# A change to a kernel

A Trainium2 kernel in Tile for eight cores. Each change is traced through the code before it is run; then its result is given, and at the end why.

## The reference

~~~python
import numpy as np
import jax
import jax.numpy as jnp
def _softmax(x, axis=-1):
    return jax.nn.softmax(x, axis=axis)
def _gelu(x):
    return jax.nn.gelu(x, approximate=True)
def _silu(x):
    return jax.nn.silu(x)
def _sigmoid(x):
    return jax.nn.sigmoid(x)
def _layernorm(x, axis=-1, eps=1e-05):
    m = jnp.mean(x, axis=axis, keepdims=True)
    v = jnp.var(x, axis=axis, keepdims=True)
    return (x - m) / jnp.sqrt(v + eps)
def _scatter_add(tgt, idx, src, axis=0):
    return tgt.at[idx].add(src)
def _segment_sum(src, seg, n):
    return jax.ops.segment_sum(src, seg, n)
kernel_name = 'mk_rec_standalone_d1_rec_r8_120f6f'
def setup_float32(seed: int=0):
    np.random.seed(seed)
    _w = jnp.asarray
    def _rec_inputs():
        import jax
        import jax.numpy as jnp
        _rk = jax.random.key(0)
        r_x = -0.000611745 + 1.00059 * jax.random.normal(jax.random.fold_in(_rk, 1), (2048, 39, 16), jnp.float32)
        return r_x
    r_x = _rec_inputs()
    def _L0_rec_setup():
        import jax, jax.numpy as jnp
        import numpy as np
        key = jax.random.key(0)
        k1, k2, k3 = jax.random.split(key, 3)
        B, M, D = (512, 39, 16)
        H = [128, 128]
        x = jax.random.normal(k1, (B, M, D), dtype=jnp.float32)
        W0 = jax.random.normal(k2, (1, M * M, H[0]), dtype=jnp.float32) * 0.05
        W1 = jax.random.normal(k3, (1, M * H[0], H[1]), dtype=jnp.float32) * 0.05
        return {'x': x, 'W0': W0, 'W1': W1}
    _L0_rec_all = _L0_rec_setup()
    _L0_rec_in = {k: v for k, v in _L0_rec_all.items() if k in ('W0', 'W1')}
    del _L0_rec_all
    return {'r_x': r_x, 'L0_rec_W0': _L0_rec_in['W0'], 'L0_rec_W1': _L0_rec_in['W1']}
def reference_float32(r_x, L0_rec_W0, L0_rec_W1):
    import jax
    import jax.numpy as jnp
    def _L0_rec_ref(x, W0, W1):
        import jax, jax.numpy as jnp
        import numpy as np
        m = x.shape[1]
        x0 = x
        xk = x
        outs = []
        for W in (W0, W1):
            Hk = xk.shape[1]
            Hn = W.shape[-1]
            Wr = W.reshape(m, Hk, Hn)
            xk = jnp.einsum('bid,bjd,ijh->bhd', x0, xk, Wr)
            outs.append(xk)
        result = jnp.concatenate(outs, axis=1)
        return jnp.sum(result, axis=-1)
    y = _L0_rec_ref(r_x, L0_rec_W0, L0_rec_W1)
    return y
_drawn_inputs = setup_float32
def setup_float32(seed=0):
    import zlib
    import numpy as np
    out = dict(_drawn_inputs(seed))
    spreads = {}
    factors = {}
    for name, (base, spread) in spreads.items():
        noise = np.random.default_rng([zlib.crc32(name.encode()), seed]).standard_normal(out[name].shape)
        drawn = base * np.exp(spread * noise) if base else spread * noise
        out[name] = jnp.asarray(drawn.astype(out[name].dtype))
    for name, factor in factors.items():
        out[name] = (out[name] * factor).astype(out[name].dtype)
    return out
def setup_inputs():
    return {k: jnp.asarray(v).astype(jnp.bfloat16) for k, v in setup_float32(0).items()}
def reference(**inputs):
    out = reference_float32(**{k: v.astype(jnp.float32) for k, v in inputs.items()})
    return jax.tree.map(lambda v: v.astype(jnp.bfloat16), out)
~~~

## The kernel

This version passes the check below.

~~~python
import numpy as np
import ml_dtypes
import concourse.bass as bass
from concourse import mybir
from concourse.replica_groups import get_cc_xor_peer_info
M = 39
SH = [(0, 0, 0), (1, 10, 19), (3, 18, 33), (16, 22, 28), (0, 7, None)]
PAIRS = [(0, 1), (0, 2), (1, 2), (0, 3), (1, 3), (2, 3), (0, 4)]
def input_shard_spec():
    return {"r_x": (("core_a", "core_b", "hbm"), None, None)}
def _consts():
    sel = np.zeros((128, 5, 128), np.float32)
    for v in range(5):
        for k in range(3):
            if SH[v][k] is None:
                continue
            for i in range(M):
                src = (i + SH[v][k]) % M
                sel[src, v, k * M + i] = 1
                sel[64 + src, v, k * M + i] = 1
    e39 = np.zeros((128, M), np.float32)
    for i in range(M):
        e39[i, i] = 1
    ident = np.eye(128, dtype=np.float32)
    mask = np.zeros((128, 2), np.float32)
    for p in range(128):
        mask[p, (p // 16) % 2] = 1
    blob = np.concatenate([sel.reshape(128, 640), e39, ident, np.zeros((128, 1), np.float32)], axis=1)
    idx = np.zeros((117, 14), np.uint32)
    for t, (u, v) in enumerate(PAIRS):
        for k in range(3):
            for i in range(M):
                if SH[v][k] is None or SH[u][k] is None:
                    continue
                p = (i + SH[u][k]) % M
                q = (i + SH[v][k]) % M
                idx[k * M + i, 2 * t] = p * M + q
                idx[k * M + i, 2 * t + 1] = q * M + p
    return blob.astype(ml_dtypes.bfloat16), idx, mask
def kernel(tc, ins, outs):
    nc = tc.nc
    with tc.manual_schedule():
        _body(tc, nc, ins, outs)
def _body(tc, nc, ins, outs):
    bf = mybir.dt.bfloat16
    f32 = mybir.dt.float32
    x, W0, W1, out = ins["r_x"], ins["L0_rec_W0"], ins["L0_rec_W1"], outs[0]
    blob, idxn, maskn = _consts()
    NB = blob.shape[1]
    cb = nc.inline_tensor(blob, name="cblob")
    ci = nc.inline_tensor(idxn, name="cidx")
    cm = nc.inline_tensor(maskn, name="cmask")
    KR = [117, 117, 117, 117, 117, 117, 78]
    TA = [0, 1, 2, 3, 4, 6, 5]
    TB = [1, 2, 3, 0, 4, 6, 5]
    POOLB = [0, 5]
    HWT = [1, 3, 6]
    A = nc.scalar.copy
    V = nc.vector.tensor_copy
    TT = ("T0", "T1", "T2", "T3")
    LL = ("L0", "L1", "L2", "L3")
    GI = ((0, 14), (14, 27), (27, 40))
    with tc.sbuf_pool(name="sb", bufs=1) as sb, tc.psum_pool(name="ps", bufs=1) as pp, \
            tc.tile_pool(name="dr", bufs=1, space=bass.MemoryType.DRAM) as dr:
        xsA = [sb.tile([128, 64, 16], bf, name=f"xsA{g}") for g in range(2)]
        xsB = sb.tile([M, 128, 16], bf, name="xsB")
        xd = dr.tile([2 * M, 2048], bf, name="xd")
        cb0 = sb.tile([128, 256], bf, name="cb0")
        cb1 = sb.tile([128, NB - 256], bf, name="cb1")
        cit = sb.tile([128, 14], mybir.dt.uint32, name="cit")
        cmt = sb.tile([128, 2], f32, name="cmt")
        w0g = [sb.tile([128, 2, 128], bf, name=f"w0g{t}") for t in range(7)]
        w0s = [sb.tile([128, 128], bf, name=f"w0s{t}") for t in range(7)]
        w1 = [sb.tile([128, 13, 128], bf, name=f"w1_{p}") for p in range(3)]
        recv = [sb.tile([128, 8, 256], bf, name=f"recv{h}") for h in range(2)]
        ot = [sb.tile([128, 256], bf, name=f"ot{h}") for h in range(2)]
        warm = sb.tile([128, 512], bf, name="warm")
        XR = [117, 117, 117, 117, 78]
        XA = [[sb.tile([128, 1024], bf, name=f"xA{v}g{g}") for g in range(2)] for v in range(5)]
        XB = [sb.tile([128, 2048], bf, name=f"xB{v}") for v in range(5)]
        Z = [[sb.tile([128, 2048], bf, name=f"z{t}h{h}") for t in range(7)] for h in range(2)]
        x1 = [[sb.tile([128, 4, 128], bf, name=f"x1h{h}k{k}") for k in range(4)] for h in range(2)]
        xb = [sb.tile([128, 16, 2, 40], bf, name=f"xb{h}") for h in range(2)]
        gs = [[sb.tile([128, b - a, 128], bf, name=f"gs{h}_{a}") for a, b in GI] for h in range(2)]
        def xtile(h, v, m):
            if h == 0:
                return XA[v][m // 8][:, (m % 8) * 128:(m % 8 + 1) * 128]
            return XB[v][:, m * 128:(m + 1) * 128]
        def load_xA(g):
            nc.sync.dma_start(out=xsA[g][64 * g:64 * g + M], in_=x[64 * g:64 * g + 64, :, :].rearrange("b i d -> i b d"))
        W0v = W0[0]
        def segs(t):
            for k, s in enumerate(SH[PAIRS[t][1]]):
                if s is None:
                    continue
                n = M - s
                nc.sync.dma_start(out=w0g[t][k * M:k * M + n], in_=bass.AP(W0v.tensor, W0v.offset + s * 128, [[40 * 128, n], [38 * s * 128, 2], [1, 128]]))
                if s:
                    nc.sync.dma_start(out=w0g[t][k * M + n:(k + 1) * M], in_=bass.AP(W0v.tensor, W0v.offset + n * 128, [[40 * 128, s], [38 * n * 128, 2], [1, 128]]))
        def xbload(v):
            nk = 3 if v < 4 else 2
            s0 = SH[v][0]
            st = SH[v][1] - SH[v][0]
            a = xd[:]
            nc.sync.dma_start(out=XB[v][0:nk * M], in_=bass.AP(a.tensor, a.offset + s0 * 2048, [[st * 2048, nk], [2048, M], [1, 2048]]))
        load_xA(0)
        nc.scalar.dma_start(out=cit[0:117], in_=ci[:, :])
        nc.scalar.dma_start(out=cb0[:], in_=cb[:, 0:256])
        load_xA(1)
        nc.sync.dma_start(out=cb1[:], in_=cb[:, 256:NB])
        nc.sync.dma_start(out=xsB[:], in_=x[128:256, :, :].rearrange("b i d -> i b d"))
        nc.sync.dma_start(out=cmt[:], in_=cm[:, :])
        segs(1)
        for k in range(2):
            nc.sync.dma_start(out=xd[k * M:(k + 1) * M], in_=xsB.rearrange("p b d -> p (b d)"))
        segs(3)
        xbload(2)
        xbload(3)
        segs(6)
        xbload(4)
        for p in range(3):
            nc.sync.dma_start(out=w1[p][:], in_=W1[0, 13 * 128 * p:13 * 128 * (p + 1)].rearrange("(i j) h -> j i h", j=128))
        nc.vector.memset(warm[:], 0.0)
        for t in range(7):
            if t in HWT:
                continue
            for o in range(2):
                nc.gpsimd.indirect_dma_start(
                    out=w0g[t][0:117, o, :], out_offset=None, in_=W0[0],
                    in_offset=bass.IndirectOffsetOnAxis(ap=cit[0:117, 2 * t + o:2 * t + o + 1], axis=0))
        for h in range(2):
            for s in range(2):
                nc.gpsimd.tensor_copy(xb[h][:, :, s, 39:40], cmt[:, s:s + 1].unsqueeze(1).to_broadcast([128, 16, 1]))
        e39 = cb1[:, 384:423]
        ident = cb1[:, 423:551]
        def selw(v):
            return cb0[:, v * 128:(v + 1) * 128] if v < 2 else cb1[:, (v - 2) * 128:(v - 1) * 128]
        def bank(tag, nm):
            return pp.tile([128, 512], f32, name=nm, tag=tag)
        ring = [0]
        def selA(v, c):
            g, n = c // 2, c % 2
            pt = bank(TT[ring[0] % 4], f"psA{v}{c}")
            ring[0] += 1
            nc.tensor.matmul(pt[:], lhsT=selw(v)[64 * g:64 * g + M], rhs=xsA[g][64 * g:64 * g + M, 32 * n:32 * n + 32, :].rearrange("p b d -> p (b d)"), start=True, stop=True)
            return XA[v][g][0:XR[v], n * 512:(n + 1) * 512], pt[0:XR[v]]
        def selB(v, c):
            pt = bank(TT[ring[0] % 4], f"psB{v}{c}")
            ring[0] += 1
            nc.tensor.matmul(pt[:], lhsT=selw(v)[0:M], rhs=xsB[:, 32 * c:32 * c + 32, :].rearrange("p b d -> p (b d)"), start=True, stop=True)
            return XB[v][0:XR[v], c * 512:(c + 1) * 512], pt[0:XR[v]]
        def zmul(h, t, eng):
            u, v = PAIRS[t]
            r = KR[t]
            if h == 0:
                for g in range(2):
                    eng.tensor_mul(Z[h][t][0:r, g * 1024:(g + 1) * 1024], XA[u][g][0:r], XA[v][g][0:r])
            else:
                eng.tensor_mul(Z[h][t][0:r], XB[u][0:r], XB[v][0:r])
        def w0add(t):
            r = KR[t]
            nc.vector.tensor_add(w0s[t][0:r], w0g[t][0:r, 0], w0g[t][0:r, 1])
            if t == 6:
                nc.vector.tensor_scalar_mul(w0s[6][0:M], w0s[6][0:M], 0.5)
        def l1(h, pl, t):
            r = KR[t]
            T = (TA, TB)[h]
            for m in range(16):
                nc.tensor.matmul(pl[m // 4][:, (m % 4) * 128:(m % 4 + 1) * 128], lhsT=Z[h][t][0:r, m * 128:(m + 1) * 128], rhs=w0s[t][0:r],
                                 start=(t == T[0] and m % 4 == 0), stop=(t == T[-1]), skip_group_check=True)
        def x1ev(h, pl):
            for k in range(4):
                (A if k % 2 == 0 else V)(x1[h][k].rearrange("p a b -> p (a b)"), pl[k][:])
        def xt(h, tags):
            px = [bank(tags[k], f"px{h}{k}") for k in range(2)]
            for m in range(16):
                nc.tensor.matmul(px[m // 8][:, (m % 8) * M:(m % 8 + 1) * M], lhsT=xtile(h, 0, m)[0:117], rhs=e39[0:117], start=True, stop=True)
            for k in range(2):
                for s in range(2):
                    nc.scalar.mul(xb[h][:, 8 * k:8 * k + 8, s, 0:M], px[k][:, 0:312].rearrange("p (m i) -> p m i", i=M), cmt[:, s:s + 1])
        def gpass(h, k, tags, engs):
            i0, i1 = GI[k]
            ni = i1 - i0
            w = 2 * ni
            pg = [bank(tags[q], f"pg{h}{k}{q}") for q in range(4)]
            for m in range(16):
                for q in range(4):
                    nc.tensor.matmul(pg[q][:, m * w:(m + 1) * w], lhsT=x1[h][m // 4][32 * q:32 * q + 32, m % 4],
                                     rhs=xb[h][32 * q:32 * q + 32, m, :, i0:i1], start=True, stop=True)
            gv = gs[h][k].rearrange("p i (m q s) -> p q m s i", q=4, s=2)
            for q in range(4):
                engs[q](gv[:, q], pg[q][:, 0:32 * ni].rearrange("p (m s i) -> p m s i", s=2, i=ni))
        def w1mm(h, po, i0, i1):
            for i in range(i0, i1):
                k = [k for k in range(3) if GI[k][0] <= i < GI[k][1]][0]
                lhs = gs[h][k][:, i - GI[k][0]]
                if i < M:
                    nc.tensor.matmul(po[:, 128:256], lhsT=lhs, rhs=w1[i // 13][:, i % 13], start=(i == 0), stop=(i == M - 1), skip_group_check=True)
                else:
                    nc.tensor.matmul(po[:, 0:128], lhsT=lhs, rhs=ident, start=False, stop=True, skip_group_check=True)
        pw = bank("L0", "pw")
        def dummy(n):
            for _ in range(n):
                nc.tensor.matmul(pw[:], lhsT=warm[:, 0:128], rhs=warm[:], start=True, stop=True)
        dummy(6)
        for g in range(2):
            evs = [(selA(0, 2 * g), selA(1, 2 * g)), (selA(0, 2 * g + 1), selA(1, 2 * g + 1))]
            for e0, e1 in evs:
                A(*e0)
                V(*e1)
        for c in range(4):
            A(*selA(2, c))
            dummy(1)
        zmul(0, 0, nc.vector)
        w0add(0)
        plA = [bank(t, f"plA{t}") for t in LL]
        l1(0, plA, 0)
        zmul(0, 1, nc.vector)
        w0add(1)
        for c in range(4):
            A(*selA(3, c))
        l1(0, plA, 1)
        zmul(0, 2, nc.vector)
        w0add(2)
        for c in range(4):
            A(*selA(4, c))
        l1(0, plA, 2)
        for c in range(4):
            A(*selB(0, c))
        zmul(0, 3, nc.vector)
        w0add(3)
        l1(0, plA, 3)
        for c in range(4):
            A(*selB(1, c))
        zmul(0, 5, nc.gpsimd)
        zmul(0, 4, nc.vector)
        w0add(4)
        l1(0, plA, 4)
        xt(0, TT[0:2])
        zmul(0, 6, nc.vector)
        w0add(6)
        w0add(5)
        l1(0, plA, 6)
        l1(0, plA, 5)
        xt(1, TT[2:4])
        for t in POOLB:
            zmul(1, t, nc.gpsimd)
        zmul(1, TB[0], nc.vector)
        x1ev(0, plA)
        plB = [bank(t, f"plB{t}") for t in TT]
        for k, t in enumerate(TB):
            if k and t not in POOLB:
                zmul(1, t, nc.vector)
            l1(1, plB, t)
            if 1 <= k <= 3:
                gpass(0, k - 1, LL, (A, A, A, A))
        x1ev(1, plB)
        poA = bank("L0", "poA")
        w1mm(0, poA, 0, 20)
        gpass(1, 0, TT, (A, V, A, V))
        w1mm(0, poA, 20, 40)
        V(ot[0][:], poA[:, 0:256])
        gpass(1, 1, LL, (A, V, A, V))
        gpass(1, 2, TT, (A, V, A, V))
        poB = bank("L0", "poB")
        w1mm(1, poB, 0, 40)
        V(ot[1][:], poB[:, 0:256])
        ov = out[:, :].rearrange("(r h p) f -> h p r f", r=8, h=2)
        with tc.collective(replica_groups=[list(range(8))], shared_outs=[recv[0][:], recv[1][:]], sems=2) as cc:
            for arm in tc.SwitchCoreId([mybir.EngineType.Pool, mybir.EngineType.SP], n=128):
                r = arm.logical % 8
                if r == 0:
                    cc.wait_entry_barrier(synchronizes=[recv[0][:], recv[1][:]])
                    for h in range(2):
                        nc.sync.dma_start(out=ov[h, :, 0], in_=ot[h][:])
                        cc.wait_inc(cc.sems[h], 7 * 8, acquire=[recv[h][:]])
                        nc.sync.dma_start(out=ov[h, :, 1:8], in_=recv[h][:, 1:8])
                else:
                    pi = get_cc_xor_peer_info(arm.logical, r, node_id_4=arm.node_id_4)
                    mask, n = 0, 0
                    for bit in range(16):
                        if (pi.peer_dma_mask >> bit) & 1 and n < 8:
                            mask |= 1 << bit
                            n += 1
                    for h in range(2):
                        cc.remote_dma(recv[h][:, r], ot[h][:], remote_sem=cc.sems[h], pid=pi.peer_pid, routing_id=pi.peer_routing_id, dma_engine_mask=mask)
~~~

## The check

Each version is built for the chip and then run in the instruction-level simulator with its race detector on. The run must end, and the outputs must be finite and agree with the reference within bounds. A version can fail by a data race, a semaphore race, a deadlock, NaN or inf, wrong values, a read of memory that it has not written, or a refusal by the build. The simulator fills memory that was never written with NaN and refuses most reads of bytes that still belong to an earlier tile. Tile gives a tile its slot at its first write; tiles of one tag take their slots in the order in which the code first writes them, while other ready work may be reordered; a deadlock over slots is found when the kernel is built.

## Change 1, to the kernel above

~~~diff
--- before.py
+++ after.py
@@ -51,15 +51,15 @@
     ci = nc.inline_tensor(idxn, name="cidx")
     cm = nc.inline_tensor(maskn, name="cmask")
     KR = [117, 117, 117, 117, 117, 117, 78]
-    TA = [0, 1, 2, 3, 4, 6, 5]
-    TB = [1, 2, 3, 0, 4, 6, 5]
-    POOLB = [0, 5]
+    TA = [0, 1, 2, 3, 4, 5, 6]
+    TB = [1, 2, 5, 3, 4, 6, 0]
+    POOLB = [5, 0]
     HWT = [1, 3, 6]
     A = nc.scalar.copy
     V = nc.vector.tensor_copy
     TT = ("T0", "T1", "T2", "T3")
     LL = ("L0", "L1", "L2", "L3")
-    GI = ((0, 14), (14, 27), (27, 40))
+    GI = ((0, 16), (16, 30), (30, 40))
     with tc.sbuf_pool(name="sb", bufs=1) as sb, tc.psum_pool(name="ps", bufs=1) as pp, \
             tc.tile_pool(name="dr", bufs=1, space=bass.MemoryType.DRAM) as dr:
         xsA = [sb.tile([128, 64, 16], bf, name=f"xsA{g}") for g in range(2)]
@@ -75,6 +75,7 @@
         recv = [sb.tile([128, 8, 256], bf, name=f"recv{h}") for h in range(2)]
         ot = [sb.tile([128, 256], bf, name=f"ot{h}") for h in range(2)]
         warm = sb.tile([128, 512], bf, name="warm")
+        scr = sb.tile([128, 8], bf, name="scr")
         XR = [117, 117, 117, 117, 78]
         XA = [[sb.tile([128, 1024], bf, name=f"xA{v}g{g}") for g in range(2)] for v in range(5)]
         XB = [sb.tile([128, 2048], bf, name=f"xB{v}") for v in range(5)]
@@ -103,9 +104,9 @@
             st = SH[v][1] - SH[v][0]
             a = xd[:]
             nc.sync.dma_start(out=XB[v][0:nk * M], in_=bass.AP(a.tensor, a.offset + s0 * 2048, [[st * 2048, nk], [2048, M], [1, 2048]]))
+        nc.sync.dma_start(out=cb0[:], in_=cb[:, 0:256])
         load_xA(0)
-        nc.scalar.dma_start(out=cit[0:117], in_=ci[:, :])
-        nc.scalar.dma_start(out=cb0[:], in_=cb[:, 0:256])
+        nc.sync.dma_start(out=cit[0:117], in_=ci[:, :])
         load_xA(1)
         nc.sync.dma_start(out=cb1[:], in_=cb[:, 256:NB])
         nc.sync.dma_start(out=xsB[:], in_=x[128:256, :, :].rearrange("b i d -> i b d"))
@@ -121,6 +122,7 @@
         for p in range(3):
             nc.sync.dma_start(out=w1[p][:], in_=W1[0, 13 * 128 * p:13 * 128 * (p + 1)].rearrange("(i j) h -> j i h", j=128))
         nc.vector.memset(warm[:], 0.0)
+        nc.scalar.copy(scr[:], warm[:, 0:8])
         for t in range(7):
             if t in HWT:
                 continue
@@ -137,16 +139,13 @@
             return cb0[:, v * 128:(v + 1) * 128] if v < 2 else cb1[:, (v - 2) * 128:(v - 1) * 128]
         def bank(tag, nm):
             return pp.tile([128, 512], f32, name=nm, tag=tag)
-        ring = [0]
-        def selA(v, c):
+        def selA(v, c, tag):
             g, n = c // 2, c % 2
-            pt = bank(TT[ring[0] % 4], f"psA{v}{c}")
-            ring[0] += 1
+            pt = bank(tag, f"psA{v}{c}")
             nc.tensor.matmul(pt[:], lhsT=selw(v)[64 * g:64 * g + M], rhs=xsA[g][64 * g:64 * g + M, 32 * n:32 * n + 32, :].rearrange("p b d -> p (b d)"), start=True, stop=True)
             return XA[v][g][0:XR[v], n * 512:(n + 1) * 512], pt[0:XR[v]]
-        def selB(v, c):
-            pt = bank(TT[ring[0] % 4], f"psB{v}{c}")
-            ring[0] += 1
+        def selB(v, c, tag):
+            pt = bank(tag, f"psB{v}{c}")
             nc.tensor.matmul(pt[:], lhsT=selw(v)[0:M], rhs=xsB[:, 32 * c:32 * c + 32, :].rearrange("p b d -> p (b d)"), start=True, stop=True)
             return XB[v][0:XR[v], c * 512:(c + 1) * 512], pt[0:XR[v]]
         def zmul(h, t, eng):
@@ -198,73 +197,76 @@
                     nc.tensor.matmul(po[:, 128:256], lhsT=lhs, rhs=w1[i // 13][:, i % 13], start=(i == 0), stop=(i == M - 1), skip_group_check=True)
                 else:
                     nc.tensor.matmul(po[:, 0:128], lhsT=lhs, rhs=ident, start=False, stop=True, skip_group_check=True)
-        pw = bank("L0", "pw")
-        def dummy(n):
-            for _ in range(n):
-                nc.tensor.matmul(pw[:], lhsT=warm[:, 0:128], rhs=warm[:], start=True, stop=True)
-        dummy(6)
-        for g in range(2):
-            evs = [(selA(0, 2 * g), selA(1, 2 * g)), (selA(0, 2 * g + 1), selA(1, 2 * g + 1))]
-            for e0, e1 in evs:
-                A(*e0)
-                V(*e1)
+        pw = bank("L3", "pw")
+        for _ in range(7):
+            nc.tensor.matmul(pw[:], lhsT=warm[:, 0:128], rhs=warm[:], start=True, stop=True)
+        ev = {}
+        for (v, c, tag) in ((0, 0, "T0"), (1, 0, "T1"), (0, 1, "T2"), (0, 2, "L0"), (1, 1, "T3"), (1, 2, "L1"), (0, 3, "L2"), (1, 3, "L3")):
+            ev[v, c] = selA(v, c, tag)
         for c in range(4):
-            A(*selA(2, c))
-            dummy(1)
+            A(*ev[0, c])
+            V(*ev[1, c])
+        CO = (0, 2, 1, 3)
+        def selsA(v, tags):
+            es = [selA(v, CO[k], tags[k]) for k in range(4)]
+            for e in es:
+                A(*e)
+        def selsB(v, tags):
+            es = [selB(v, k, tags[k]) for k in range(4)]
+            for e in es:
+                A(*e)
+        selsA(2, TT)
+        selsA(3, LL)
         zmul(0, 0, nc.vector)
         w0add(0)
-        plA = [bank(t, f"plA{t}") for t in LL]
+        plA = [bank(t, f"plA{t}") for t in TT]
         l1(0, plA, 0)
         zmul(0, 1, nc.vector)
         w0add(1)
-        for c in range(4):
-            A(*selA(3, c))
+        selsA(4, LL)
         l1(0, plA, 1)
         zmul(0, 2, nc.vector)
         w0add(2)
-        for c in range(4):
-            A(*selA(4, c))
+        selsB(0, LL)
         l1(0, plA, 2)
-        for c in range(4):
-            A(*selB(0, c))
         zmul(0, 3, nc.vector)
         w0add(3)
+        zmul(0, 5, nc.gpsimd)
         l1(0, plA, 3)
-        for c in range(4):
-            A(*selB(1, c))
-        zmul(0, 5, nc.gpsimd)
+        selsB(1, LL)
         zmul(0, 4, nc.vector)
         w0add(4)
+        xt(0, LL[0:2])
         l1(0, plA, 4)
-        xt(0, TT[0:2])
         zmul(0, 6, nc.vector)
         w0add(6)
         w0add(5)
+        xt(1, LL[2:4])
+        l1(0, plA, 5)
         l1(0, plA, 6)
-        l1(0, plA, 5)
-        xt(1, TT[2:4])
         for t in POOLB:
             zmul(1, t, nc.gpsimd)
         zmul(1, TB[0], nc.vector)
         x1ev(0, plA)
-        plB = [bank(t, f"plB{t}") for t in TT]
+        plB = [bank(t, f"plB{t}") for t in LL]
         for k, t in enumerate(TB):
             if k and t not in POOLB:
                 zmul(1, t, nc.vector)
             l1(1, plB, t)
             if 1 <= k <= 3:
-                gpass(0, k - 1, LL, (A, A, A, A))
+                gpass(0, k - 1, TT, (A, A, A, A))
         x1ev(1, plB)
-        poA = bank("L0", "poA")
-        w1mm(0, poA, 0, 20)
-        gpass(1, 0, TT, (A, V, A, V))
-        w1mm(0, poA, 20, 40)
+        poA = bank("T0", "poA")
+        w1mm(0, poA, 0, 30)
+        gpass(1, 0, LL, (A, V, A, V))
+        w1mm(0, poA, 30, 40)
         V(ot[0][:], poA[:, 0:256])
-        gpass(1, 1, LL, (A, V, A, V))
-        gpass(1, 2, TT, (A, V, A, V))
+        gpass(1, 1, TT, (A, V, A, V))
         poB = bank("L0", "poB")
-        w1mm(1, poB, 0, 40)
-        V(ot[1][:], poB[:, 0:256])
+        w1mm(1, poB, 0, 16)
+        gpass(1, 2, ("T0", "L1", "L2", "L3"), (A, V, A, V))
+        w1mm(1, poB, 16, 40)
+        A(ot[1][:], poB[:, 0:256])
         ov = out[:, :].rearrange("(r h p) f -> h p r f", r=8, h=2)
         with tc.collective(replica_groups=[list(range(8))], shared_outs=[recv[0][:], recv[1][:]], sems=2) as cc:
             for arm in tc.SwitchCoreId([mybir.EngineType.Pool, mybir.EngineType.SP], n=128):
~~~

### Trace

1. Diff, in order.
 - `TA`, `TB`, `POOLB`: order of layer-1 terms, and so the start and stop flags.
 - `GI` widths go from 14/13/13 to 16/14/10: `gs` shapes and columns of the `pg` banks.
 - `scr`, a new [128, 8] bf16 tile, and `nc.scalar.copy(scr[:], warm[:, 0:8])`.
 - `cb0` and `cit` loads move to the sync queue; `cb0` goes first.
 - `selA`/`selB` take a tag; `ring` goes. `pw` moves from L0 to L3, with 7 dummy matmuls and no later ones.
 - The first eight selections use all eight banks; then `selsA`/`selsB`, with `CO`.
 - `plA` moves to T, `plB` to L; `xt` to L; `gpass(0)` to T; `gpass(1)` to L, T, then T0/L1/L2/L3; `poA` to T0, `poB` stays L0.
 - `w1mm` splits become 0–30/30–40 and 0–16/16–40; the `ot[1]` copy moves to scalar.

2. Term orders. The `l1(0, plA, t)` calls run 0,1,2,3,4,5,6, matching `TA`. Start comes from `t == T[0] and m % 4 == 0`: for t=0, m=0,4,8,12 each clear a different bank. m=1,2,3 find clear bits and overwrite; later terms add. This is the idiom in the Trainium skill's PSUM page: `first_mm` only on the first matmul in the bank, groups on disjoint columns. Stop falls on t=6, whose K=78; outputs still cover 128 partitions. For h=1 the loop itself runs over `TB`, so start is t=1 and stop is t=0, each term once.

3. Does every Z operand exist before its l1? For h=0: t=0 needs XA0, XA1; t=1 and 2 need XA2; t=3 and 4 need XA3; t=5 needs XA2, XA3; t=6 needs XA4. `selsA(2)`, `selsA(3)`, and `selsA(4)` all precede the zmul that uses them. `zmul(0, 5, nc.gpsimd)` now precedes `l1(0, plA, 3)` and follows `selsA(3, LL)`. For h=1, `zmul(1, TB[0])` writes t=1; the loop writes t=2,3,4,6; Pool writes t=5 and t=0 before the loop. All seven have one writer. XB0 and XB1 come from `selsB`, XB2 to XB4 from unchanged `xbload` lines. Each `w0add(t)` stands before `l1(0, plA, t)`, including 6 then 5.

4. Does the wider `GI` overflow a bank? k=0: ni=16, w=32, m=15 writes columns 480 to 512, and the read is `0:32 * ni` = 0:512. That is exactly 512 fp32, one 2 KiB bank. k=1: w=28, end 448. k=2: w=20, end 320. Each evacuation reads just what was written. The `gs` slices hold 16+14+10=40 columns, as before in total; names `gs0_0`, `gs0_16`, `gs0_30` differ. In `w1mm`, i=15 maps to k=0 slot 15, i=16 to k=1 slot 0, i=30 to k=2 slot 0, i=39 to slot 9. The last xb column, 39, is written by Pool and lies in (30, 40). Weight indices `w1[i // 13][:, i % 13]` do not depend on GI.

5. `scr`: warm is memset whole on vector, and the new ScalarE copy reads 8 columns of it after that line; Tile makes the dependence. Nobody reads scr. SBUF growth is 16 bytes before padding, so no sum is needed. An SBUF to SBUF copy is legal on ScalarE.

6. Moved loads: `cb0` and `cit` are fully written where read (cit rows 0:117; cb0 all). Completion order on the queue is not FIFO, but each is its own tile with its own tracked dependence, and the gathers read `cit[0:117, ...]`. The transfers are plain, with no cast, legal on SP.

7. First eight selections. Tags T0,T1,T2,L0,T3,L1,L2,L3 are distinct, so holding all eight before the first evacuation needs eight banks, and eight exist. Can L3 stick on `pw`? Its only accessors are the seven matmuls earlier on TensorE, so it frees. The keys cover v=0,1 and c=0..3, and the loop `A(*ev[0, c])`, `V(*ev[1, c])` drains each once. Those A and V instructions wait only on matmuls already issued.

8. Slot walk over T: eight selections; `selsA(2, TT)` after drains; plA (held from l1(0,0) to x1ev(0)); `gpass(0, 0..2, TT)`; poA; `gpass(1, 1, TT)`; one T0 for `gpass(1, 2)`. Is any T tile requested while plA is open? `selsA(4)`, `selsB(0)`, `selsB(1)` and both xt calls use L. No.

9. Over L: pw/selections; `selsA(3)`, `selsA(4)`, `selsB(0)`, `selsB(1)`, each four tags drained by A before the next set; xt(0) on L0,L1; xt(1) on L2,L3; plB; `gpass(1, 0, LL)`; poB on L0; `gpass(1, 2)` on L1,L2,L3. While plB is open (l1(1,1) to x1ev(1)), the interleaved gpass uses T only. x1ev(0) is written before the first gpass.

10. Tail: is T0 contended? poA takes T0, its 30 matmuls, then `gpass(1, 0, LL)`, then the last 10, then `V(ot[0]...)`; only then `gpass(1, 1, TT)`. poB opens on L0 after gpass(1,0) drained; `w1mm(1, poB, 0, 16)` reads gs[1][0] only, already produced. gpass(1,2) avoids L0, taking T0 freed by gpass(1,1). Then i=16..39 use gs[1][1] and gs[1][2]. No cycle: each wait names an earlier instruction.

11. Is the split accumulation harmed? poB receives start only at i=0; between i=15 and 16 the gpass writes T0/L1/L2/L3, so their start flags clear other banks' bits. i=39 has start=False on columns 0:128, whose bits i=0 cleared over the whole bank, so it overwrites. The same holds for poA around gpass(1,0) in L.

12. Row tiles: in gpass, q=0..3 start at partitions 32q and write concurrently; tags per q are distinct in every call, T0/L1/L2/L3 included. Within gpass different row tiles therefore never share a bank, so they cannot access one at the same time, which is what the Trainium skill's PSUM page demands. Reuse of a bank by another shape follows an evacuation by another engine.

13. `CO` = 0,2,1,3 pairs tags with c values; the destination is computed from c inside `selA`, so all four quarters get written. `selsB` keeps 0..3.

14. `A(ot[1][:], poB[:, 0:256])` reads columns 128:256 (i<39) and 0:128 (i=39), both written. ot[1] is bf16 SBUF, allowed on ScalarE; the remote sends depend on it through Tile. The collective code is untouched.

15. Weighing: no fault followed. The riskiest new access is gpass k=0 filling a full bank, closed by 16·32 = 512 columns; next is poB held open across gpass(1,2), closed by the tag tuple `("T0", "L1", "L2", "L3")`. The builder's treatment of slots under manual scheduling is not printed, but no order in the text requires a later release. The forecast is a pass.

Verdict before the run: it passes the check (chance of passing: 90 in 100).

### Result

The version passed the check.

## Why change 1 passed

A near version gave wrong values:

~~~text
AssertionError: relative error 3.904761e-02 > 2e-2
assert 0.03904761442731928 < 0.02
~~~

From that version to this one:

~~~diff
--- before.py
+++ after.py
@@ -76,4 +76,5 @@
         ot = [sb.tile([128, 256], bf, name=f"ot{h}") for h in range(2)]
         warm = sb.tile([128, 512], bf, name="warm")
+        scr = sb.tile([128, 8], bf, name="scr")
         XR = [117, 117, 117, 117, 78]
         XA = [[sb.tile([128, 1024], bf, name=f"xA{v}g{g}") for g in range(2)] for v in range(5)]
@@ -122,5 +123,5 @@
             nc.sync.dma_start(out=w1[p][:], in_=W1[0, 13 * 128 * p:13 * 128 * (p + 1)].rearrange("(i j) h -> j i h", j=128))
         nc.vector.memset(warm[:], 0.0)
-        nc.scalar.copy(w1[0][:, 0, 0:8], warm[:, 0:8])
+        nc.scalar.copy(scr[:], warm[:, 0:8])
         for t in range(7):
             if t in HWT:
~~~

The easiest place to break was the added ScalarE copy of zeros. `nc.vector.memset(warm[:], 0.0)` makes its source zero, so it overwrites whatever it targets. Here the target is `scr`, a tile of its own that no line reads, so the zeros reach no result.

The near version aimed the copy at `w1[0][:, 0, 0:8]`. In program order the `w1` loads come first, so Tile orders the copy after the load of those bytes. Nothing races; eight loaded weight columns of i=0 simply become zero. `w1mm` then uses `w1[i // 13][:, i % 13]` at i=0, and eight of the 128 columns in `po[:, 128:256]` lose one of 39 terms.

If all terms weigh alike, the lost share is 8/(128·39) = 1/624, with root 0.040. The message gives 0.0390. It names no tensor, so the tie rests on the differing lines and this estimate. The rule comes from the code's order and Tile's tracking of writes after writes.

The other risks close too: 16·32 = 512 columns fill exactly one bank, the open `plA` and `plB` keep to T and L, and the last `gpass` avoids L0 while `poB` holds it.

The trace in hindsight. Step 5 decided it: "Nobody reads scr" is the fact that separates this version from the near one. The trace did not ask what the zeros would do in another target, and step 15 ranked the full bank and `poB` as the riskiest places instead.

Step 8 is false where it lists "eight selections" in the walk over T: only four of the first eight, with tags T0 to T3, use T; the other four use L. Its conclusion stands.

The last sentence of step 12 is false for L3: no engine evacuates `pw`, so `selA(1, 3, "L3")`, whose operands start at partition 64, reuses that bank after the K=128 dummy matmuls with no evacuation between them.

Step 15 left slot treatment under manual scheduling open. The pass settles that this order builds and ends in the simulator; a run on a chip is not run.

To carry over. When a kernel gains a copy or memset whose result looks unused, check which tile it writes, what was loaded there earlier in program order, and who reads it later. Ordered writes race with nothing yet can still erase loaded weights.
